# A change to a kernel

A Trainium2 kernel in raw Bass. Each change is traced through the code before it is run; then its result is given, and at the end why.

## The inputs

The reference program's inputs, by name, type and shape:

~~~text
x: float32 [6250, 128]
src: int32 [106250]
dst: int32 [106250]
edge_attr_128: float32 [106250, 128]
edge_weight: float32 [106250]
L0_gnn_W1: float32 [3, 128, 128]
L0_gnn_b1: float32 [3, 128]
L0_gnn_g1: float32 [3, 128]
L0_gnn_be1: float32 [3, 128]
L0_gnn_W2: float32 [3, 128, 128]
L0_gnn_b2: float32 [3, 128]
L0_gnn_gbn: float32 [2, 128]
L0_gnn_bbn: float32 [2, 128]
L1_gnn_W1: float32 [128, 128]
L1_gnn_b1: float32 [128]
L1_gnn_W2: float32 [128, 128]
L1_gnn_b2: float32 [128]
L2_gnn_W_l: float32 [128, 128]
L2_gnn_b_l: float32 [128]
L2_gnn_W_r: float32 [128, 128]
L2_gnn_gamma: float32 [128]
L2_gnn_beta: float32 [128]
L3_gnn_W_pool: float32 [128, 128]
L3_gnn_b_pool: float32 [128]
L3_gnn_W1_self: float32 [128, 128]
L3_gnn_W1_neigh: float32 [128, 128]
L3_gnn_b1: float32 [128]
L3_gnn_W2_self: float32 [128, 128]
L3_gnn_W2_neigh: float32 [128, 128]
L3_gnn_b2: float32 [128]
~~~

## The kernel

This version passes the check below. Parts that the changes do not touch are left out, as marked.

~~~python
import numpy as np
from contextlib import ExitStack
import concourse.bass as bass
from concourse import mybir
N = 6250
E = 106250
D = 128
GT = 8
G = 2 * -(-E // (2 * 128 * GT))
T = G * GT
EP = T * 128
GE = GT * 128
W = 128
NR = N + 150
BLK = 625
NBLK = N // BLK
# ... lines 17 to 20 left out
MAX_PASS = 0
CPIECE = 1 << 22
CROW = 32000
CJ = 640
SUBJ = 5
NSUB = 10
NPAN = 4
# ... lines 28 to 33 stand in the diff
KRS = GE - 128 + NEAR
NWP = 3
ZPARTS = 5
ZEROS_AT = {"built": 5, "dense1": (1, 2) * 5, "taken1": 5, "dense2": (1, 0) * 5, "taken2": 10,
            "dense3": (1, 0) * 5, "taken3": 5}
WEIGH_AT = {2: (0,) + (5,) * 8 + (0,), 3: (4,) * 9 + (0,), 4: (6,) * 4 + (4,) + (0,) * 5}
BN_EPS = 1e-5
NORM_EPS = 1e-12
def build_program(nc, a, out):
    F32, I32, BF16 = mybir.dt.float32, mybir.dt.int32, mybir.dt.bfloat16
    ALU, ACT, AX = mybir.AluOpType, mybir.ActivationFunctionType, mybir.AxisListType
    ctx = ExitStack()
    with ctx:
        def sb(name, shape, dt=F32):
            return ctx.enter_context(nc.sbuf_tensor(name, shape, dt))
        def sem(name):
            return ctx.enter_context(nc.semaphore(name))
# ... lines 51 to 53 left out
        counts = nc.dram_tensor("counts", [NBLK + 1, CPIECE], BF16).ap()
# ... lines 55 to 59 left out
        counts_flat = counts.rearrange("c (e o) -> (c e) o", o=1)
        X = sb("X", [128, N])
        HH = sb("HH", [128, 6400])
        AA = sb("AA", [128, 6400])
        BB = sb("BB", [128, 6400])
# ... lines 65 to 67 left out
        PAN = sb("PAN", [128, 6400])
        gbuf = [PAN[:, b * GT * D:(b + 1) * GT * D].rearrange("p (k f) -> p k f", k=GT) for b in range(2)]
        sel = [PAN[:, (2 + b) * GT * W:(3 + b) * GT * W].rearrange("p (k f) -> p k f", k=GT) for b in range(2)]
        panel = [PAN[:, :].bitcast(BF16)[:, u * SUBJ * CJ:(u + 1) * SUBJ * CJ].rearrange("p (j d) -> p j d", j=SUBJ)
                 for u in range(NPAN)]
        turned_panel = [w.rearrange("p j d -> p (j d)")[:, 0:TW] for w in panel]
        turned_tile = [w.rearrange("p (j d) -> p j d", j=SUBJ) for w in turned_panel]
        stage = [X[:, :].bitcast(BF16)[:, u * TW:(u + 1) * TW].rearrange("p (t k n) -> p t k n", t=TPB, n=TN)
# ... lines 76 to 83 left out
        src_i = sb("src_i", [128, T + 2 * GT], I32)
        dst_f = sb("dst_f", [128, T])
        src_f = sb("src_f", [128, T + 2 * GT])
        flag_i = sb("flag_i", [1, 1], I32)
        keyloc = sb("keyloc", [128, T + GT])
        ew = sb("ew", [128, T + GT])
        is_end = sb("is_end", [128, T], BF16)
        idx_slot = [sb(f"idx_slot{b}", [128, GT], I32) for b in range(2)]
        col_slot = [sb(f"col_slot{b}", [128, GT]) for b in range(2)]
        ident = sb("ident", [128, 128])
        iota = sb("iota", [128, W])
        ones = sb("ones", [128, 128])
# ... lines 96 to 101 stand in the diff
        ones_h = sb("ones_h", [128, 128], BF16)
        spare = sb("spare", [128, T])
        mask = spare[:, 0:NEAR]
        acc = [sb(f"acc{b}", [128, GT]) for b in range(2)]
        lo_f = sb("lo_f", [128, GT])
        hi_f = sb("hi_f", [128, GT])
        lo_i = sb("lo_i", [128, GT], I32)
        hi_i = sb("hi_i", [128, GT], I32)
# ... lines 110 to 112 left out
        val_slot = [sb(f"val_slot{b}", [128, GT], BF16) for b in range(2)]
# ... lines 114 to 132 left out
        scan_rows = scan_rows_flat.rearrange("p (k f) -> p k f", k=GT)
        diag = B[:, 5 * GE:6 * GE].rearrange("p (k e) -> p k e", k=GT)
        tmp = [PAN[:, 3600 + j * T:3600 + (j + 1) * T] for j in range(3)]
        dst_i, next_i, next_f = tmp[0].bitcast(I32), tmp[1].bitcast(I32), tmp[2]
        least = B[:, 2560 + 4 * T:2560 + 4 * T + G]
        far = PAN[:, 0:T - 1]
        zneed_f = PAN[0:1, 1024:1024 + G]
# ... lines 140 to 145 stand in the diff
        src_h = DEG[0:G, 2128:2128 + KRW].bitcast(I32)
        row_i = row_h[:, 128:128 + GE]
        prev_i = row_h[:, 127:127 + GE]
        key_row = DEG[0:G, 3408:3408 + KRW]
        row_pen = DEG[0:G, 4688:4688 + GE]
        in_sums = DEG[0:TN, 5728:5728 + NBLK * NBLK * TPB].rearrange("p (c j) -> p c j", c=NBLK)
        in_mat = [BB[0:TN, b * 640:b * 640 + BLK].rearrange("p (j n) -> p j n", n=TN) for b in range(2)]
        near_w, near_k, same, before, behind = (BB[0:G, j * KRW:(j + 1) * KRW] for j in range(5))
        near_i = near_k.bitcast(I32)
# ... lines 155 to 158 left out
        share_at = spare[:, :].bitcast(I32)
        share = dst_f
# ... lines 161 to 165 left out
        wpanel = [w.rearrange("p (j d) -> p j d", j=SUBJ)
                  for w in (XP2[:, :].bitcast(F32), PAN[:, 0:3200], PAN[:, 3200:6400])]
# ... lines 168 to 193 left out
        const_ready = sem("const_ready")
# ... lines 195 to 206 left out
        zeroed = sem("zeroed")
        plan_ready = sem("plan_ready")
# ... lines 209 to 214 left out
        slot_ready = sem("slot_ready")
        counted = [sem(f"counted{b}") for b in range(2)]
# ... lines 217 to 219 left out
        panel_in = [sem(f"panel_in{u}") for u in range(NPAN)]
        panel_used = sem("panel_used")
# ... lines 222 to 231 left out
        scale_full = sem("scale_full")
        scale_kept = sem("scale_kept")
        near_in = sem("near_in")
        blank_out = sem("blank_out")
        blanked = [sem(f"blanked{c}") for c in range(NBLK)]
        shares_blank = sem("shares_blank")
        share_rows_out = sem("share_rows_out")
        kw_in = [sem(f"kw_in{b}") for b in range(2)]
        kw_used = sem("kw_used")
        share_ready = sem("share_ready")
        shares_out = sem("shares_out")
        wpanel_in = [sem(f"wpanel_in{u}") for u in range(NWP)]
        wpanel_used = sem("wpanel_used")
        unit_chain = sem("unit_chain")
        unit_rows = sem("unit_rows")
        unit_full = sem("unit_full")
        unit_kept = sem("unit_kept")
        dense_full = sem("dense_full")
        dense_taken = sem("dense_taken")
        rows_split = sem("rows_split")
# ... lines 252 to 290 left out
        def cols(i, b):
            return bass.ds(i * (2 * BLK) + b * BLK, BLK)
        def tiles(i, b, ahead=0):
            return bass.ds(i * (2 * GT) + (b + ahead) * GT, GT)
        def bc(col, n):
            return col.to_broadcast([128, n])
# ... lines 297 to 299 left out
        def pool_gather(pool, q, source):
            for g in range(G):
# ... lines 302 to 305 left out
                for k in range(GT):
                    t = g * GT + k
                    nc.gpsimd.indirect_dma_start(
                        out=gbuf[g % 2][:, k, :], out_offset=None, in_=source,
                        in_offset=bass.IndirectOffsetOnAxis(ap=src_i[:, t:t + 1], axis=0),
# ... lines 311 to 315 left out
        def piece(of, c):
            return of[bass.ds(c, 1), 0:128 * CROW].rearrange("a (p f) -> (a p) f", p=128)
        def load_panel(eng, n, of, i, b, s, also=None):
            u = b * NSUB + s
            need = i * (2 * NSUB) + (NBLK * NSUB * n + u + 1)
            if also is not None:
                need = eng.snap(need, min_val=1, max_val=NBLK * NSUB * (n + 1))
                eng.wait_ge(also, need)
            eng.wait_ge(panel_used, need)
            eng.dma_start(panel[u % NPAN].rearrange("p j d -> p (j d)"),
                          piece(of, i * 2 + b)[:, s * SUBJ * CJ:(s + 1) * SUBJ * CJ]).then_inc(panel_in[u % NPAN], 16)
        def sp_turned_panels(sp, n):
            with sp.Fori(0, NBLK // 2) as i:
                for b in range(2):
                    for s in range(NSUB):
                        u = b * NSUB + s
                        sp.wait_ge(panel_used, i * (2 * NSUB) + (NBLK * NSUB * n + u + 1))
                        sp.dma_start(turned_panel[u % NPAN],
                                     turned[bass.ds(i * 2 + b, 1), :, s * TW:(s + 1) * TW].rearrange("a p f -> (a p) f")
                                     ).then_inc(panel_in[u % NPAN], 16)
        def sp_panels(sp, n, of, also=None):
            with sp.Fori(0, NBLK // 2) as i:
                for b in range(2):
                    for s in range(NSUB):
                        load_panel(sp, n, of, i, b, s, also)
        def pe_dense(pe, n, turns=False, degrees=False, scales=False, own=True, taken=None):
            taken = (dense_taken, NBLK * n + 1) if taken is None else taken
            uses = 2 * NSUB // NPAN
            with pe.Fori(0, NBLK // 2) as i:
                for b in range(2):
# ... lines 346 to 362 left out
                    for s in range(NSUB):
                        u = b * NSUB + s
                        pe.wait_ge(xp_ready, NBLK * n + s + 1)
                        pe.wait_ge(panel_in[u % NPAN], i * (16 * uses) + 16 * (uses * (NBLK // 2) * n + u // NPAN + 1))
                        for j in range(SUBJ):
                            for part in range(3):
                                for h, (lo, w) in enumerate(((0, HALF), (HALF, BLK - HALF))):
                                    last = nc.tensor.matmul(dense_ps[b][h], xpart[part][0:TN, s * SUBJ + j, :],
                                                            (turned_tile if scales else panel)[u % NPAN]
                                                            [0:TN, j, lo:lo + w],
                                                            start=(s == 0 and j == 0 and part == 0),
                                                            stop=(not own and s == NSUB - 1 and j == SUBJ - 1
                                                                  and part == 2))
                        for t in range(TPB if turns else 0):
                            m = (u * TPB + t) % 4
                            pe.wait_ge(turn_taken, i * (2 * NSUB * TPB) + (u * TPB + t + 1))
                            for j in range(SUBJ):
                                last = nc.tensor.transpose(turn_ps[m][0:TN, j, 0:TN],
                                                           panel[u % NPAN][0:TN, j, t * TN:(t + 1) * TN],
                                                           ident_h[0:TN, 0:TN])
                            last.then_inc(turn_full, 1)
                        if not turns:
                            last.then_inc(panel_used, 1)
                    for t in range(TPB if own else 0):
                        h, lo = (0, t * TN) if t < 3 else (1, t * TN - HALF)
                        for part in range(3):
                            last = nc.tensor.matmul(
                                dense_ps[b][h][:, lo:lo + TN],
                                xpart[part][0:TN, bass.ds(i * (2 * TPB) + (b * TPB + t), 1), :]
# ... lines 392 to 395 left out
        def keep_dense(act, n, i, b):
            act.wait_ge(dense_full, NBLK * n + i * 2 + (b + 1))
            for h, (lo, w) in enumerate(((0, HALF), (HALF, BLK - HALF))):
                at = bass.ds(i * (2 * BLK) + (b * BLK + lo), w)
# ... lines 400 to 447 left out
        def zero_piece(act, c):
            zeros = SSB[:, 0:1000].bitcast(BF16).unsqueeze(1).to_broadcast([128, CROW // 2000, 2000])
            act.dma_start(counts[c:c + 1, 0:128 * CROW].rearrange("a (p r f) -> (a p) r f", p=128, f=2000),
                          zeros).then_inc(zero_out[c % 2], 16)
        def act_zero(act):
            for c in range(NBLK):
                act.wait_ge(zero_out[c % 2], 16 * (c // 2 + 1))
                act.sem_inc(zeroed, 1)
                if c + 1 < NBLK:
                    zero_piece(act, c + 1)
        def act_build(act):
            act_zero(act)
            act.wait_ge(plan_ready, 2)
# ... lines 461 to 465 left out
            def groups_done(i, b):
                need = act.value_load(gneed_i[0:1, bass.ds(i * 2 + b, 1)], min_val=1, max_val=G)
                act.wait_ge(built, need)
            def turn_panel(i, b, s):
                u = b * NSUB + s
                if not isinstance(i, int) or u >= NTURN:
                    act.wait_ge(turned_out[u % NTURN], i * (16 * 2 * NSUB // NTURN) + 16 * (u // NTURN))
                for t in range(TPB):
                    m = (u * TPB + t) % 4
                    act.wait_ge(turn_full, i * (2 * NSUB * TPB) + (u * TPB + t + 1))
                    nc.scalar.activation(stage[u % NTURN][0:TN, t, :, :], turn_ps[m][0:TN, :, 0:TN], ACT.Copy,
                                         accum_out=in_sums[:, s, bass.ds(i * (2 * TPB) + (b * TPB + t), 1)]
                                         ).then_inc(turn_taken, 1)
                act.sem_inc(panel_used, 1)
                act.wait_ge(turn_taken, i * (2 * NSUB * TPB) + (u * TPB + TPB + 4))
                act.dma_start(turned[s:s + 1, :, bass.ds(i * (2 * TW) + b * TW, TW)].rearrange("a p f -> (a p) f"),
                              stage[u % NTURN].rearrange("p t k n -> p (t k n)")).then_inc(turned_out[u % NTURN], 16)
            def chunk(i, b):
                groups_done(i, b)
                loads(i, b, range(NPAN))
                for s in range(NSUB):
                    turn_panel(i, b, s)
                    if s + NPAN < NSUB:
                        loads(i, b, (s + NPAN,))
# ... lines 490 to 493 left out
            with act.Fori(1, NBLK // 2) as i:
# ... lines 495 to 501 left out
        def sp_build(sp, late_loads):
            def keys_in(i, b):
                sp.wait_ge(kr_used, i * 2 + (b + 1))
                row = key_rows[bass.ds(i * 2 + b, 1), 1:1 + KRS]
# ... lines 506 to 510 left out
            sp.dma_start(blank.rearrange("p (m f) -> p m f", m=8),
                         SSB[:, 0:800].unsqueeze(1).to_broadcast([128, 8, 800])).then_inc(blank_out, 16)
            for at in (0, EP + 128):
                sp.dma_start(share_rows[0:1, at:at + 128], SSB[0:1, 0:128]).then_inc(share_rows_out, 16)
            with sp.Fori(1, G // 2) as i:
                for b in range(2):
                    keys_in(i, b)
        def pool_build(pool):
# ... lines 519 to 535 stand in the diff
                pool.wait_ge(share_ready, g + 1)
# ... lines 537 to 542 stand in the diff
        places = [0]
        def placed_after(dve, ins):
            places[0] += 1
            ins.then_inc(place_chain, 1)
            dve.wait_ge(place_chain, places[0])
        def divided(dve, tmp, of, by, shift):
            tmp_i = tmp[2].bitcast(I32)
            placed_after(dve, nc.vector.tensor_scalar(tmp_i, of, 1.0 / by, shift, ALU.mult, ALU.subtract))
            placed_after(dve, nc.vector.tensor_copy(tmp[0], tmp_i))
            placed_after(dve, nc.vector.scalar_tensor_tensor(out=tmp[1], in0=tmp[0], scalar=-float(by), in1=of,
                                                     op0=ALU.mult, op1=ALU.add))
            placed_after(dve, nc.vector.scalar_tensor_tensor(out=tmp[0], in0=tmp[1], scalar=float(by), in1=tmp[0],
                                                     op0=ALU.is_ge, op1=ALU.add))
            placed_after(dve, nc.vector.scalar_tensor_tensor(out=tmp[1], in0=tmp[0], scalar=-float(by), in1=of,
                                                     op0=ALU.mult, op1=ALU.add))
        def dve_places(dve):
            divided(dve, tmp, dst_f[:, :], BLK, 0.4992)
            placed_after(dve, nc.vector.tensor_scalar(hi_gap, tmp[0], float(NBLK), float(CPIECE), ALU.subtract, ALU.mult))
            placed_after(dve, nc.vector.tensor_tensor(out=lo_gap, in0=tmp[1], in1=lo_spare, op=ALU.subtract))
            divided(dve, tmp, src_f[:, 0:T], TN, 0.496)
            placed_after(dve, nc.vector.scalar_tensor_tensor(out=lo_gap, in0=tmp[0], scalar=float(CJ), in1=lo_gap,
                                                     op0=ALU.mult, op1=ALU.add))
            placed_after(dve, nc.vector.scalar_tensor_tensor(out=lo_gap, in0=tmp[1], scalar=float(CROW), in1=lo_gap,
                                                     op0=ALU.mult, op1=ALU.add))
            placed_after(dve, nc.vector.scalar_tensor_tensor(out=key_e, in0=keyloc[:, 0:T], scalar=KEYW, in1=src_f[:, 0:T],
                                                     op0=ALU.mult, op1=ALU.add))
        def dve_late_plan(dve):
            placed_after(dve, nc.vector.tensor_tensor(
                out=under, in0=base_f.unsqueeze(1).to_broadcast([1, NBLK, G]),
                in1=limits[:, :].unsqueeze(2).to_broadcast([1, NBLK, G]), op=ALU.is_lt))
# ... lines 573 to 578 stand in the diff
                                                             op0=ALU.is_lt, op1=ALU.mult))
            placed_after(dve, nc.vector.scalar_tensor_tensor(out=turn_tmp[1], in0=firsts[:, :], scalar=1000.0, in1=hi_gap,
                                                             op0=ALU.is_lt, op1=ALU.mult))
            placed_after(dve, nc.vector.tensor_tensor(out=turn_tmp[2].bitcast(I32), in0=turn_tmp[0], in1=lo_spare,
                                                      op=ALU.add))
            placed_after(dve, nc.vector.tensor_scalar(turn_tmp[0].bitcast(I32), turn_tmp[1], float(NBLK * CPIECE), None,
                                                      ALU.add))
            placed_after(dve, nc.vector.tensor_tensor(out=share_at, in0=turn_tmp[2].bitcast(I32),
                                                      in1=turn_tmp[0].bitcast(I32), op=ALU.bitwise_or))
        def share_keys(dve, backs):
            if backs:
                dve.wait_ge(back_full, NBLK * backs + 2)
            placed_after(dve, nc.vector.scalar_tensor_tensor(out=share_key, in0=keyloc[:, 0:T], scalar=KEYW,
                                                             in1=src_i[:, 0:T], op0=ALU.mult, op1=ALU.add))
        shares_begun = [0]
        def dve_shares(dve, n):
            for g in range(shares_begun[0], shares_begun[0] + n):
                b = g % 2
                dve.wait_ge(kw_in[b], 32 * (g // 2 + 1))
                for k in range(GT):
                    t = g * GT + k
                    last = nc.vector.scalar_tensor_tensor(
                        out=share_junk[k], in0=KW[b][0][:, k * 128:k * 128 + NEAR], scalar=share_key[:, t:t + 1],
                        in1=KW[b][1][:, k * 128:k * 128 + NEAR], op0=ALU.is_equal, op1=ALU.mult,
                        accum_out=share[:, t:t + 1])
# ... lines 604 to 607 left out
        def split_rows(dve, n, rows, rest, i, b, at, taken, value):
# ... lines 609 to 611 left out
            nc.vector.tensor_tensor(out=rest, in0=rows, in1=xpart[0][0:TN, at, :], op=ALU.subtract).then_inc(taken, 1)
# ... lines 613 to 615 left out
            nc.vector.tensor_tensor(out=xpart[2][0:TN, at, :], in0=rest, in1=xpart[1][0:TN, at, :],
                                    op=ALU.subtract).then_inc(xp_ready, 1)
        def dve_split(dve, r):
            with dve.Fori(0, NBLK // 2) as i:
                for b in range(2):
                    dve.wait_ge(rows_staged, NBLK * r + i * 2 + (b + 3))
                    split_rows(dve, r + 1, ST[b][0:TN, :, :], left[b][0:TN, :, :], i, b,
                               bass.ds(i * (2 * TPB) + b * TPB, TPB), ss_kept, NBLK * r + i * 2 + (b + 3))
        def dve_build(dve):
# ... lines 625 to 628 left out
            def one_group(i, b):
                at = lambda k, n: bass.ds(i * (2 * GT) + (b * GT + k), n)
                step = lambda j: i * 8 + (4 * b + j)
                dve.wait_ge(kr_in[b], i * 16 + 16)
                for k in range(GT):
                    last = nc.vector.scalar_tensor_tensor(
                        out=junk[k], in0=KR[b][:, k * 128:k * 128 + NEAR], scalar=key_e[:, at(k, 1)], in1=mask[:, :],
                        op0=ALU.is_equal, op1=ALU.mult, accum_out=acc[b][:, k:k + 1])
                last.then_inc(kr_used, 1)
                dve.wait_ge(kr_used, i * 2 + (b + 3))
                nc.vector.scalar_tensor_tensor(out=lo_f[:, :], in0=acc[b][:, :], scalar=1000.0,
                                               in1=lo_gap[:, at(0, GT)], op0=ALU.is_lt, op1=ALU.mult
                                               ).then_inc(slot_chain, 1)
                nc.vector.scalar_tensor_tensor(out=hi_f[:, :], in0=acc[b][:, :], scalar=1000.0,
                                               in1=hi_gap[:, at(0, GT)], op0=ALU.is_lt, op1=ALU.mult
                                               ).then_inc(slot_chain, 1)
                dve.wait_ge(slot_chain, step(2))
                nc.vector.tensor_tensor(out=lo_i[:, :], in0=lo_f[:, :], in1=lo_spare[:, at(0, GT)],
                                        op=ALU.add).then_inc(slot_chain, 1)
                nc.vector.tensor_scalar(hi_i[:, :], hi_f[:, :], float(NBLK * CPIECE), None, ALU.add
                                        ).then_inc(slot_chain, 1)
                dve.wait_ge(slot_chain, step(4))
                if not isinstance(i, int) or i:
                    dve.wait_ge(counted[b], i * (16 * GT))
                    dve.sem_inc(built, 1)
                nc.vector.tensor_copy(val_slot[b][:, :], acc[b][:, :])
                nc.vector.tensor_copy(firsts[:, at(0, GT)], acc[b][:, :])
                nc.vector.tensor_tensor(out=idx_slot[b][:, :], in0=lo_i[:, :], in1=hi_i[:, :],
                                        op=ALU.bitwise_or).then_inc(slot_ready, 1)
            for b in range(2):
                one_group(0, b)
            dve_late_plan(dve)
            dve.wait_ge(loaded, 16 * 5)
            for i in range(NBLK // 2):
                for b in range(2):
                    one_group(i + 1, b)
                    at = slice((2 * i + b) * TPB, (2 * i + b + 1) * TPB)
                    split_rows(dve, 0, x_rows[:, at, :], x_rows[:, at, :], i, b, at, rows_split, i * 2 + (b + 1))
            with dve.Fori(1 + NBLK // 2, G // 2) as i:
                for b in range(2):
                    one_group(i, b)
            for b in range(2):
                dve.wait_ge(counted[b], 16 * GT * (G // 2))
# ... lines 672 to 674 left out
        def dve_unit_weights(dve):
# ... lines 676 to 683 left out
            nc.vector.tensor_tensor_scan(before[:, 0:128 + GE], same[:, 0:128 + GE], near_w[:, 0:128 + GE],
                                         zero_c[0:G, :], ALU.mult, ALU.add)
            step(2, nc.vector.tensor_tensor_scan(behind[:, KRW - 2:127:-1], same[:, KRW - 1:128:-1],
                                                 near_w[:, KRW - 2:127:-1], zero_c[0:G, :], ALU.mult, ALU.add))
            step(3, nc.vector.tensor_tensor(out=before[:, inner], in0=before[:, inner], in1=behind[:, inner], op=ALU.add))
            step(4, nc.vector.tensor_tensor(out=before[:, inner], in0=before[:, inner], in1=near_w[:, inner],
                                            op=ALU.subtract))
# ... lines 691 to 705 left out
        def dve_row_sums(dve):
            dve.wait_ge(turn_taken, NBLK * NSUB * TPB + 4)
            nc.vector.tensor_reduce(out=rin[0:TN, :], in_=in_sums.rearrange("p c j -> p j c"), axis=AX.X, op=ALU.add)
# ... lines 709 to 713 left out
            with dve.Fori(0, NBLK // 2) as i:
                for b in range(2):
                    dve.wait_ge(in_kept, i * 2 + (b + 1))
                    nc.vector.tensor_tensor(
                        out=in_mat[b], in0=ident[0:TN, 0:TN].unsqueeze(1).to_broadcast([TN, TPB, TN]),
                        in1=rin[0:TN, bass.ds(i * (2 * TPB) + b * TPB, TPB)].unsqueeze(2).to_broadcast([TN, TPB, TN]),
                        op=ALU.mult).then_inc(in_diag, 1)
                    for p in range(NSUB):
                        u = b * NSUB + p
                        dve.wait_ge(panel_in[u % NPAN], i * 80 + 16 * (25 + u // NPAN + 1))
                        nc.vector.tensor_reduce(
                            out=sums[:, bass.ds(i * 2 + b, 1), p * SUBJ:(p + 1) * SUBJ].rearrange("p a j -> p (a j)"),
                            in_=panel[u % NPAN][0:TN, :, 0:BLK], axis=AX.X, op=ALU.add).then_inc(panel_summed, 1)
            dve.wait_ge(panel_summed, 2 * NBLK * NSUB + NPAN)
            nc.vector.tensor_reduce(out=rdeg[0:TN, :], in_=sums.rearrange("p c j -> p j c"), axis=AX.X, op=ALU.add)
# ... lines 729 to 733 left out
        def dve_mean(dve):
            def scale(i, b):
                nc.vector.tensor_tensor(
                    out=scale_mat[b], in0=ident[0:TN, 0:TN].unsqueeze(1).to_broadcast([TN, TPB, TN]),
                    in1=rdeg[0:TN, bass.ds(i * (2 * TPB) + b * TPB, TPB)].unsqueeze(2).to_broadcast([TN, TPB, TN]),
                    op=ALU.mult).then_inc(scale_diag, 1)
            def mean(i, b):
                dve.wait_ge(scale_kept, i * 2 + (b + 3))
                dve.wait_ge(panel_used, NPAN + NBLK * NSUB * 3 + i * (2 * NSUB) + (b + 1) * NSUB)
                for h, (lo, w) in enumerate(((0, HALF), (HALF, BLK - HALF))):
                    at = bass.ds(i * (2 * BLK) + (b * BLK + lo), w)
# ... lines 745 to 755 left out
        def dve_in_mean(dve):
            share_keys(dve, 2)
            for c in range(NBLK):
                dve_shares(dve, WEIGH_AT[4][c])
                dve.wait_ge(panel_used, NPAN + NBLK * NSUB * 4 + (c + 1) * NSUB)
# ... lines 761 to 767 left out
        def dve_weighted(dve):
            for c in range(NBLK):
                dve.wait_ge(wpanel_used, (c + 1) * NSUB)
# ... lines 771 to 834 left out
        def act_max(act):
# ... lines 836 to 846 left out
            with act.Fori(0, G // 2 - 1) as i:
# ... lines 848 to 854 left out
        def invert(dve, array, floor, n, i=None):
            part = array[:, 0:N] if i is None else array[:, bass.ds(i * CHUNK, CHUNK)]
# ... lines 857 to 866 left out
        def dve_max(dve, q, clears):
            nc.vector.memset(A[:, :], 0.0).then_inc(pass_clear, 1)
            placed_after(dve, nc.vector.scalar_tensor_tensor(out=keyloc[:, 0:T], in0=keyloc[:, 0:T], scalar=1.0,
                                                             in1=is_end[:, :], op0=ALU.add, op1=ALU.mult))
            placed_after(dve, nc.vector.tensor_scalar(keyloc[:, 0:T], keyloc[:, 0:T], 1.0, None, ALU.subtract))
            dve.wait_ge(pass_clear, clears)
            with dve.Fori(0, G // 2) as i:
                for b in range(2):
                    base = dve.value_load(base_i[0:1, bass.ds(i * 2 + b, 1)], min_val=0, max_val=N)
                    at = lambda k, n: bass.ds(i * (2 * GT) + (b * GT + k), n)
# ... lines 877 to 879 left out
                    nc.vector.tensor_tensor_scan(scan[b], pen[b], msg_ps[b], scan[1 - b][:, GE - 1:GE],
                                                 ALU.add, ALU.max).then_inc(scanned, 1)
                    nc.vector.tensor_tensor(
                        out=sel[b][:, :, :], in0=iota[:, :].unsqueeze(1).to_broadcast([128, GT, W]),
                        in1=keyloc[:, at(0, GT)].unsqueeze(2).to_broadcast([128, GT, W]),
# ... lines 885 to 887 left out
                    nc.vector.tensor_tensor(out=A[:, bass.ds(base, W)], in0=A[:, bass.ds(base, W)],
                                            in1=agg_ps[b], op=ALU.add).then_inc(placed, 1)
            dve.wait_ge(placed, 2 + G * (q + 1))
        def sp_max(sp):
            with sp.Fori(0, G // 2) as i:
                for b in range(2):
                    sp.wait_ge(scanned, i * 2 + (b + 1))
                    sp.dma_start(pen[b], start_penalty[bass.ds(i * 2 + b, 1), :].to_broadcast([128, GE])
                                 ).then_inc(pen_in[b], 16)
        def block_matmul(ps, left, src, i, b, start, stop):
            nc.tensor.matmul(ps[:, 0:512], left, src[:, bass.ds(i * (2 * BLK) + b * BLK, 512)],
                             start=start, stop=stop)
            return nc.tensor.matmul(ps[:, 512:BLK], left,
                                    src[:, bass.ds(i * (2 * BLK) + (b * BLK + 512), BLK - 512)],
                                    start=start, stop=stop)
        def pe_linear(pe, n, terms, after_src=None, free=None):
            with pe.Fori(0, NBLK // 2) as i:
# ... lines 905 to 914 left out
        def act_linear(act, n, func, bias, dst):
            with act.Fori(0, NBLK // 2) as i:
# ... lines 917 to 919 left out
        def in_pairs(eng, block_of, row_of):
# ... lines 921 to 925 left out
            with eng.Fori(1, NBLK // 2 - 1) as i:
# ... lines 927 to 948 left out
        def act_affine(act, m, src, dst=None, ss=None):
            act.wait_ge(bn_coef, m + 1)
            if ss is None:
                with act.Fori(0, NBLK // 2) as i:
# ... lines 953 to 962 left out
        def dve_stats(dve, n, s, src):
            with dve.Fori(0, NBLK // 2) as i:
                for b in range(2):
                    dve.wait_ge(lin_taken, NBLK * n + i * 2 + (b + 3))
                    for h, (lo, w) in enumerate(((0, 313), (313, 312))):
                        nc.vector.bn_stats(stats[:, bass.ds(i * 4 + (2 * b + h), 1), :].rearrange("p a s -> p (a s)"),
                                           src[:, bass.ds(i * (2 * BLK) + (b * BLK + lo), w)]
                                           ).then_inc(stats_done, 1)
        def dve_batchnorm(dve, m, gamma, beta):
# ... lines 972 to 977 left out
            nc.vector.tensor_tensor(out=cf[:, 4:5], in0=vec[beta], in1=cf[:, 2:3],
                                    op=ALU.subtract).then_inc(bn_coef, 1)
# ... lines 980 to 989 left out
        def pe_rows(pe, r):
            with pe.Fori(0, NBLK // 2) as i:
# ... lines 992 to 1000 left out
        def sp_keep_rows(sp, r):
            with sp.Fori(0, NBLK // 2) as i:
                for b in range(2):
                    sp.wait_ge(rows_staged, NBLK * r + i * 2 + (b + 3))
                    sp.dma_start(h_rows[0:TN, bass.ds(i * (2 * TPB) + b * TPB, TPB), :], ST[b][0:TN, :, :]
                                 ).then_inc(rows_out[b], 16)
        def load_wpanel(sp, u):
            c, p = divmod(u, NSUB)
            sp.dma_start(wpanel[u % NWP].rearrange("p j d -> p (j d)"),
                         piece(shares, c)[:, p * SUBJ * CJ:(p + 1) * SUBJ * CJ]).then_inc(wpanel_in[u % NWP], 16)
        def sp_first_wpanels(sp):
            sp.wait_ge(shares_out, 16 * T)
            sp.wait_ge(summed, G + 2)
            for u in range(NWP):
                load_wpanel(sp, u)
        def sp_wpanels(sp):
            for u in range(NWP, NBLK * NSUB):
                sp.wait_ge(wpanel_used, u - NWP + 1)
                load_wpanel(sp, u)
        def sp_rows(sp, r, where):
            with sp.Fori(0, NBLK // 2) as i:
# ... lines 1022 to 1025 left out
        def dve_rownorm(dve, k, r, term, after, twice=False, by_length=False, pieces=None):
            def add(i, b):
# ... lines 1028 to 1031 left out
                elif twice:
                    ins = nc.vector.scalar_tensor_tensor(out=SS[b][:, :], in0=X[:, cols(i, b)], scalar=2.0,
                                                         in1=term[:, cols(i, b)], op0=ALU.mult, op1=ALU.add)
                else:
                    ins = nc.vector.tensor_tensor(out=SS[b][:, :], in0=X[:, cols(i, b)],
                                                  in1=term[:, cols(i, b)], op=ALU.add)
                ins.then_inc(ss_ready, 1)
            def normalize(i, b):
# ... lines 1040 to 1047 left out
                if by_length:
# ... lines 1049 to 1053 left out
                    last = nc.vector.tensor_tensor(out=var, in0=var, in1=mean, op=ALU.add)
# ... lines 1055 to 1067 left out
                for j in range(TPB):
# ... lines 1069 to 1072 left out
                    else:
                        last = nc.vector.tensor_scalar(ST[b][0:TN, j, :], row, row_mv[0:TN, b, j, 0:1],
                                                       row_sd[0:TN, b, j:j + 1], ALU.subtract, ALU.mult)
                last.then_inc(rows_staged, 1)
                if pieces is not None:
                    done = (pieces - 2) * NBLK + i * 2 + (b + 1)
                    dve.wait_ge(rows_staged, NBLK * r + i * 2 + (b + 3))
                    split_rows(dve, pieces, ST[b][0:TN, :, :], left[b][0:TN, :, :], i, b,
                               bass.ds(i * (2 * TPB) + b * TPB, TPB), rows_split, done)
            in_pairs(dve, add, normalize)
        def act_rownorm(act, k, r, into=None, by_length=False):
            def root(i, b):
                act.wait_ge(row_var, NBLK * k + i * 2 + (b + 1))
                nc.scalar.activation(row_sd[0:TN, b, :], row_mv[0:TN, b, :, 1], ACT.Sqrt,
                                     bias=zero_c[0:TN, :] if by_length else eps_bn[0:TN, :],
                                     scale=float(D) if by_length else 1.0).then_inc(row_rooted, 1)
# ... lines 1089 to 1103 left out
        def act_squares(act):
            with act.Fori(0, NBLK // 2) as i:
# ... lines 1106 to 1108 left out
            with act.Fori(0, NBLK // 2) as i:
# ... lines 1110 to 1113 left out
        def pe_squares(pe):
            with pe.Fori(0, NBLK // 2) as i:
# ... lines 1116 to 1120 left out
        def dve_unit(dve):
            with dve.Fori(0, NBLK // 2) as i:
# ... lines 1123 to 1133 left out
        def dve_times(dve, dst, other, op, tell, after=None):
            with dve.Fori(0, NBLK // 2) as i:
# ... lines 1136 to 1140 left out
        def dve_keep(dve, r):
            with dve.Fori(0, NBLK // 2) as i:
# ... lines 1143 to 1151 left out
        def pool_general(pool, n, source):
            slots = pool.alloc_register(f"general_slots{n}")
            pool.reg_mov(slots, 3 * T * n + 3)
            with pool.Fori(0, T // 2) as i:
                for b in range(2):
                    pool.wait_ge(general_slots, pool.snap(slots, min_val=3, max_val=21 * T))
                    pool.reg_add(slots, slots, 3)
                    nc.gpsimd.indirect_dma_start(
                        out=gbuf[b][:, 0, :], out_offset=None, in_=source,
                        in_offset=bass.IndirectOffsetOnAxis(ap=idx_slot[b][:, 0:1], axis=0),
                    ).then_inc(gathered[b], 16)
        def pe_general(pe, n):
            with pe.Fori(0, T // 2) as i:
# ... lines 1165 to 1170 left out
        def dve_general(dve, n, keys, index, scale=None, extra=None, extra_cols=None, maximum=False,
# ... lines 1172 to 1179 left out
            with dve.Fori(0, T // 2) as i:
                for b in range(2):
                    t = bass.ds(i * 2 + b, 1)
                    nc.vector.tensor_copy(idx_slot[b][:, 0:1], index[:, t]).then_inc(general_slots, 1)
# ... lines 1184 to 1189 left out
                    with dve.Fori(0, 128) as e:
                        key = dve.value_load(keys[0:1, bass.ds(i * 256 + e + b * 128, 1)], min_val=0, max_val=N)
                        col = bass.ds(key, 1)
                        nc.vector.tensor_tensor(out=A[:, col], in0=A[:, col], in1=agg_ps[b][:, bass.ds(e, 1)],
                                                op=ALU.max if maximum else ALU.add)
                        if extra is not None:
                            nc.vector.tensor_tensor(out=extra[:, col], in0=extra[:, col],
                                                    in1=extra_ps[b][:, bass.ds(e, 1)], op=ALU.add)
# ... lines 1198 to 1208 left out
        def load_flag(eng):
            eng.wait_ge(flag_ready, 1)
            flag[eng] = eng.snap(eng.value_load(flag_i[0:1, 0:1], min_val=0, max_val=1))
        flag = {}
        @block.sync
        def _(sp):
# ... lines 1215 to 1227 left out
            def usual(sp):
# ... lines 1229 to 1231 left out
                for u in range(NTURN):
                    sp.wait_ge(turned_out[u], 16 * NBLK * NSUB // NTURN)
                sp.dma_start(X[:, :], a["x_t"]).then_inc(loaded, 16)
                sp_panels(sp, 1, counts, also=panel_summed)
                sp.wait_ge(panel_summed, 2 * NBLK * NSUB + NPAN)
# ... lines 1237 to 1239 left out
            def general(sp):
                late_loads()
                sp.dma_start(X[:, :], a["x_t"]).then_inc(loaded, 16)
# ... lines 1243 to 1256 left out
        def _(pool):
            nc.gpsimd.memset(ident[:, :], 1.0).then_inc(const_ready, 1)
            nc.gpsimd.iota(iota[:, :], pattern=[[1, W]], base=0, channel_multiplier=0,
                           allow_small_or_imprecise_dtypes=True).then_inc(const_ready, 1)
            nc.gpsimd.memset(mask[:, 0:127], 1024.0).then_inc(const_ready, 1)
            nc.gpsimd.memset(mask[:, 127:NEAR], 1.0).then_inc(const_ready, 1)
            nc.gpsimd.iota(limits[:, :], pattern=[[BLK, NBLK]], base=BLK, channel_multiplier=0,
# ... lines 1264 to 1270 stand in the diff
            load_flag(pool)
            either(pool, lambda: pool_build(pool), lambda: pool_general(pool, 0, a["x"]))
            with pool.If(flag[pool] != 0):
                for q in (1, 2):
                    rows_written(pool, q)
                    pool_general(pool, q, table)
            rows_written(pool, 3)
# ... lines 1278 to 1292 left out
        def _(act):
# ... lines 1294 to 1313 left out
            act_rownorm(act, 0, 2, into=X)
# ... lines 1315 to 1318 left out
            act_rownorm(act, 1, 3, into=X)
# ... lines 1320 to 1324 left out
            act_rownorm(act, 2, 4, into=X)
# ... lines 1326 to 1333 left out
        def _(dve):
# ... lines 1335 to 1339 left out
            dve.sem_inc(panel_summed, NBLK * NSUB + NPAN)
            dve.sem_inc(panel_used, NPAN)
# ... lines 1342 to 1354 left out
            link(dve, nc.vector.tensor_reduce(out=least, in_=dst_f[:, :].rearrange("p (g k) -> p g k", k=GT),
                                              axis=AX.X, op=ALU.min))
            link(dve, nc.vector.tensor_reduce(out=most, in_=dst_f[:, :].rearrange("p (g k) -> p g k", k=GT),
                                              axis=AX.X, op=ALU.max))
            dve.sem_inc(lohi_done, 1)
            link(dve, nc.vector.tensor_tensor(out=row_pen, in0=row_i, in1=prev_i, op=ALU.is_lt))
            link(dve, nc.vector.tensor_reduce(out=lohi[0:G, 2:3], in_=row_pen, axis=AX.X, op=ALU.add))
            dve.wait_ge(lohi_ps, 1)
            link(dve, nc.vector.tensor_reduce(out=lohi[0:G, 1:2], in_=PS[0:G, 128:256], axis=AX.X, op=ALU.max))
            link(dve, nc.vector.tensor_reduce(out=lohi[0:G, 0:1], in_=PS[0:G, 0:128], axis=AX.X, op=ALU.min))
            dve.sem_inc(lohi_done, 1)
            link(dve, nc.vector.tensor_scalar(key_row, row_h, lohi[0:G, 0:1], KEYW, ALU.subtract, ALU.mult))
            link(dve, nc.vector.tensor_tensor(out=key_row, in0=key_row, in1=src_h, op=ALU.add))
            dve.sem_inc(key_done, 1)
            link(dve, nc.vector.tensor_tensor(out=lohi[0:G, 3:4], in0=lohi[0:G, 1:2], in1=lohi[0:G, 0:1],
                                              op=ALU.subtract))
            link(dve, nc.vector.tensor_scalar(lohi[0:G, 3:4], lohi[0:G, 3:4], float(W), lohi[0:G, 2:3],
                                              ALU.is_ge, ALU.add))
            link(dve, nc.vector.tensor_tensor(out=far, in0=dst_f[:, 1:T], in1=dst_f[:, 0:T - 1], op=ALU.is_equal))
            link(dve, nc.vector.scalar_tensor_tensor(out=far, in0=dst_f[:, 0:T - 1], scalar=float(N), in1=far,
                                                     op0=ALU.is_lt, op1=ALU.mult))
            link(dve, nc.vector.tensor_reduce(out=long_seg[:, :], in_=far, axis=AX.X, op=ALU.max))
# ... lines 1377 to 1381 left out
            link(dve, nc.vector.tensor_scalar(row_pen, row_pen, 1.0, BIG, ALU.subtract, ALU.mult))
# ... lines 1383 to 1390 left out
            link(dve, nc.vector.tensor_tensor(
                out=beyond, in0=zneed_f.unsqueeze(2).to_broadcast([1, G, NBLK]),
                in1=limits[:, :].unsqueeze(1).to_broadcast([1, G, NBLK]), op=ALU.is_ge))
            link(dve, nc.vector.tensor_reduce(out=zneed_f, in_=beyond, axis=AX.X, op=ALU.add))
            link(dve, nc.vector.tensor_scalar(zneed_i[:, :], zneed_f, 1.0, float(NBLK), ALU.add, ALU.min))
            dve.sem_inc(plan_ready, 1)
            link(dve, nc.vector.tensor_tensor(
                out=keyloc[:, 0:T].rearrange("p (g k) -> p g k", k=GT),
                in0=dst_f[:, :].rearrange("p (g k) -> p g k", k=GT),
                in1=PS[:, 512:512 + G].unsqueeze(2).to_broadcast([128, G, GT]), op=ALU.subtract))
            link(dve, nc.vector.tensor_copy(base_f, PS[0:1, 512:512 + G]))
            clears = 0
            for m in range(3):
# ... lines 1404 to 1415 left out
                with dve.Else():
# ... lines 1417 to 1421 left out
                    dve_general(dve, m, a["dst_flat"], src_i, extra=DEG if m == 0 else None, start=A if m else X)
# ... lines 1423 to 1466 left out
            def general_weighted():
                dve_general(dve, 6, a["dst_flat"], src_i, scale=ew)
                nc.vector.tensor_tensor(out=A[:, 0:N], in0=A[:, 0:N], in1=WS[:, 0:N], op=ALU.mult)
                dve.drain()
                dve_times(dve, A, DEG, ALU.mult, lin_src)
            either(dve, lambda: dve_weighted(dve), general_weighted)
            dve.wait_ge(ss_kept, 5 * NBLK + 2)
# ... lines 1474 to 1480 stand in the diff
            pe.wait_ge(lohi_done, 2)
            nc.tensor.matmul(PS[:, 512:512 + G], lohi[0:G, 0:1].to_broadcast([G, 128]), ident[0:G, 0:G],
                             start=True, stop=True)
            nc.tensor.matmul(PS[:, 512 + G:512 + 2 * G], lohi[0:G, 1:2].to_broadcast([G, 128]), ident[0:G, 0:G],
                             start=True, stop=True).then_inc(base_ps, 1)
            pe.wait_ge(lohi_done, 3)
            nc.tensor.matmul(PS[0:1, 1024:1025], lohi[0:G, 3:4], ones[0:G, 0:1], start=True, stop=False)
# ... lines 1488 to 1511 left out
            pe_linear(pe, 8, [("L2_W_l", A), ("L2_W_r", X)], after_src=(lin_src, 3 * NBLK), free=(lin_src, 4 * NBLK))
            pe_rownorm(pe, 2, 4, kept=4)
            pe_linear_rows(pe, 9, 5, "L3_W_pool", X)
            either(pe, lambda: pe_max(pe, MAX_PASS), lambda: pe_general(pe, 5))
            pe_linear(pe, 10, [("L3_W1_self", X), ("L3_W1_neigh", A)], after_src=(lin_src, 4 * NBLK))
# ... lines 1517 to 1537 left out
def kernel(**inputs):
# ... lines 1539 to 1556 left out
    arrays = {
# ... lines 1558 to 1570 left out
        "weights": np.ascontiguousarray(np.stack(
            [pick(n, m).T if t else pick(n, m) for n, m, t in WEIGHTS.values()], axis=1)),
        "vectors": np.ascontiguousarray(np.stack([pick(n, m) for n, m in VECTORS.values()], axis=1)),
# ... lines 1574 to 1580 left out
~~~

## The check

Each version is built for the chip and then run in the instruction-level simulator with its race detector on. The run must end, and the outputs must be finite and agree with the reference within bounds. A version can fail by a data race, a semaphore race, a deadlock, NaN or inf, wrong values, a read of memory that it has not written, or a refusal by the build. The simulator fills memory that was never written with NaN and refuses most reads of bytes that still belong to an earlier tile.

## Change 1, to the kernel above

~~~diff
--- before.py
+++ after.py
@@ -28,6 +28,7 @@
 HALF = 375
 TW = SUBJ * BLK
 NTURN = 4
+LAG = 5
 KEYW = 8192.0
 KRW = GE + 256
 NEAR = 255
@@ -96,6 +97,7 @@
         base_i = sb("base_i", [1, G], I32)
         zneed_i = sb("zneed_i", [1, G], I32)
         gneed_i = sb("gneed_i", [1, NBLK], I32)
+        pneed_i = sb("pneed_i", [1, G], I32)
         gneed_f = sb("gneed_f", [1, NBLK])
         limits = sb("limits", [1, NBLK])
         ident_h = sb("ident_h", [128, 128], BF16)
@@ -140,6 +142,9 @@
         base_f = PAN[0:1, 1280:1280 + G]
         beyond = PAN[0:1, 2048:2048 + NBLK * G].rearrange("p (g c) -> p g c", c=NBLK)
         under = PAN[0:1, 2048:2048 + NBLK * G].rearrange("p (c g) -> p c g", g=G)
+        group_no = PAN[0:1, 1536:1536 + G]
+        pneed_f = PAN[0:1, 1664:1664 + G]
+        since = PAN[0:1, 2048:2048 + NBLK * G].rearrange("p (g c) -> p g c", c=NBLK)
         most = B[:, 2560 + 4 * T + G:2560 + 4 * T + 2 * G]
         key_i = DEG[:, 0:T + 2 * GT].bitcast(I32)
         row_h = DEG[0:G, 848:848 + KRW].bitcast(I32)
@@ -519,17 +524,26 @@
             pool.wait_ge(plan_ready, 1)
             group = pool.alloc_register("count_group")
             pool.reg_mov(group, 1)
-            with pool.Fori(0, G // 2) as i:
-                for b in range(2):
-                    g = pool.snap(group, min_val=1, max_val=G)
-                    need = pool.value_load(zneed_i[0:1, bass.ds(i * 2 + b, 1)], min_val=1, max_val=NBLK)
-                    pool.wait_ge(zeroed, need)
-                    pool.wait_ge(slot_ready, g)
-                    pool.reg_add(group, group, 1)
-                    for k in range(GT):
-                        nc.gpsimd.indirect_dma_start(
-                            out=counts_flat, out_offset=bass.IndirectOffsetOnAxis(ap=idx_slot[b][:, k:k + 1], axis=0),
-                            in_=val_slot[b][:, k:k + 1], in_offset=None).then_inc(counted[b], 16)
+            def one_group(i, b, behind):
+                g = pool.snap(group, min_val=1, max_val=G)
+                need = pool.value_load(zneed_i[0:1, bass.ds(i * 2 + b, 1)], min_val=1, max_val=NBLK)
+                pool.wait_ge(zeroed, need)
+                if behind:
+                    panels = pool.value_load(pneed_i[0:1, bass.ds(i * 2 + b, 1)], min_val=NPAN,
+                                             max_val=NPAN + NBLK * NSUB)
+                    pool.wait_ge(panel_used, panels)
+                pool.wait_ge(slot_ready, g)
+                pool.reg_add(group, group, 1)
+                for k in range(GT):
+                    nc.gpsimd.indirect_dma_start(
+                        out=counts_flat, out_offset=bass.IndirectOffsetOnAxis(ap=idx_slot[b][:, k:k + 1], axis=0),
+                        in_=val_slot[b][:, k:k + 1], in_offset=None).then_inc(counted[b], 16)
+            for b in range(2):
+                one_group(0, b, False)
+            pool.wait_ge(plan_ready, 2)
+            with pool.Fori(1, G // 2) as i:
+                for b in range(2):
+                    one_group(i, b, True)
         def pool_shares(pool):
             need = pool.value_load(zneed_i[0:1, 0:1], min_val=1, max_val=NBLK)
             for g in range(G):
@@ -537,6 +551,8 @@
                 pool.wait_ge(shares_blank, need)
                 need = pool.value_load(zneed_i[0:1, min(g + 1, G - 1):min(g + 1, G - 1) + 1], min_val=1, max_val=NBLK)
                 for t in range(g * GT, (g + 1) * GT):
+                    if t > 1:
+                        pool.wait_ge(shares_out, 16 * (t - 1))
                     nc.gpsimd.indirect_dma_start(
                         out=shares_flat, out_offset=bass.IndirectOffsetOnAxis(ap=share_at[:, t:t + 1], axis=0),
                         in_=share[:, t:t + 1], in_offset=None).then_inc(shares_out, 16)
@@ -573,6 +589,12 @@
             placed_after(dve, nc.vector.tensor_reduce(out=gneed_f[:, :], in_=under, axis=AX.X, op=ALU.add))
             placed_after(dve, nc.vector.tensor_scalar(gneed_i[:, :], gneed_f[:, :], 1.0, None, ALU.max))
             placed_after(dve, nc.vector.tensor_copy(ident_h[:, :], ident[:, :]))
+            placed_after(dve, nc.vector.tensor_tensor(
+                out=since, in0=group_no.unsqueeze(2).to_broadcast([1, G, NBLK]),
+                in1=gneed_f[:, :].unsqueeze(1).to_broadcast([1, G, NBLK]), op=ALU.subtract))
+            placed_after(dve, nc.vector.tensor_scalar(since, since, 0.0, float(NSUB), ALU.max, ALU.min))
+            placed_after(dve, nc.vector.tensor_reduce(out=pneed_f, in_=since, axis=AX.X, op=ALU.add))
+            placed_after(dve, nc.vector.tensor_scalar(pneed_i[:, :], pneed_f, float(NPAN), None, ALU.add))
             dve.sem_inc(plan_ready, 1)
         def dve_share_places(dve):
             placed_after(dve, nc.vector.scalar_tensor_tensor(out=turn_tmp[0], in0=firsts[:, :], scalar=1000.0, in1=lo_gap,
@@ -1264,7 +1286,9 @@
                            allow_small_or_imprecise_dtypes=True).then_inc(const_ready, 1)
             nc.gpsimd.iota(lo_spare, pattern=[[128, T]], base=1 << 20, channel_multiplier=1,
                            allow_small_or_imprecise_dtypes=True).then_inc(const_ready, 1)
-            pool.wait_ge(const_ready, 6)
+            nc.gpsimd.iota(group_no, pattern=[[1, G]], base=-LAG, channel_multiplier=0,
+                           allow_small_or_imprecise_dtypes=True).then_inc(const_ready, 1)
+            pool.wait_ge(const_ready, 7)
             nc.gpsimd.affine_select(out=ident[:, :], in_=ident[:, :], compare_op=ALU.is_equal, fill=0.0, base=0,
                                     pattern=[[-1, 128]], channel_multiplier=1).then_inc(const_ready, 1)
             nc.gpsimd.memset(X[:, :].bitcast(BF16)[:, 0:NTURN * TW], 0.0).then_inc(stage_ready, 1)
@@ -1474,7 +1498,7 @@
             dve_rownorm(dve, 4, 7, A, after=(lin_taken, 11 * NBLK + 2))
         @block.tensor
         def _(pe):
-            pe.wait_ge(const_ready, 7)
+            pe.wait_ge(const_ready, 8)
             pe.wait_ge(lohi_done, 1)
             nc.tensor.transpose(PS[0:G, 0:128], least, ident[:, :])
             nc.tensor.transpose(PS[0:G, 128:256], most, ident[:, :]).then_inc(lohi_ps, 1)
~~~

### Trace

1. The hunks in order.
 - Hunk 1: constant `LAG = 5`.
 - Hunk 2: new SBUF tensor `pneed_i`, [1, G] int32.
 - Hunk 3: views `group_no` (PAN row 0, columns 1536 on), `pneed_f` (1664 on), `since` (2048 on).
 - Hunk 4: `pool_build` peels groups 0 and 1, waits `plan_ready` 2, then each later group also waits on `panel_used`.
 - Hunk 5: `pool_shares` waits `shares_out` at `16 * (t - 1)` before scatter t, for t > 1.
 - Hunk 6: four DVE instructions in `dve_late_plan` fill `pneed_i`.
 - Hunk 7: a GpSimd iota into `group_no`; Pool's `const_ready` wait goes from 6 to 7.
 - Hunk 8: PE's `const_ready` wait goes from 7 to 8.

2. Sizes. 106250 / 2048 rounds up to 52, so G = 104, T = 832, EP = 106496, GE = 1024. `pneed_i` adds 416 bytes per partition. The total cannot be formed because allocations are left out; the growth is small.

3. Do the new views overlap live bytes? In PAN, `far` takes 0..830, `zneed_f` 1024..1127, `base_f` 1280..1383, `group_no` 1536..1639, `pneed_f` 1664..1767, `since` 2048..3087, and `tmp` 3600..6095. `since` shares its bytes with `beyond` and `under`. `beyond` is consumed through `link` before `plan_ready` 1. `under` is consumed by the reduction into `gneed_f`, whose `placed_after` waits for completion. The overlap is only with dead data.

4. Can a panel load overwrite `group_no` too early? Panel 0 covers PAN columns 0..1599 and panel 1 covers 1600..3199. ACT loads them after `act.wait_ge(plan_ready, 2)`, and the second `plan_ready` increment follows the last new `placed_after`. Closed.

5. Is the iota visible to DVE? Pool's seven counted instructions before its wait are the ident memset, iota, two mask memsets, `limits`, `lo_spare` and `group_no`. The wait for 7 is therefore the exact total, and `affine_select` brings 8. PE waits 8, then increments `lohi_ps`, and DVE has `dve.wait_ge(lohi_ps, 1)` long before `dve_late_plan`. That chain orders the write before the read. Whether another engine waits on `const_ready` directly is in left-out lines.

6. Legality and values of the plan. `since[g, c] = (g - 5) - gneed_f[c]`, shapes [1, 104, 10] on both broadcasts. The in-place `tensor_scalar` clips to 0..10, the reduction sums over c, and 4 is added. All values are small integers in fp32, and the result lies in 4..104, inside `min_val=NPAN, max_val=NPAN + NBLK * NSUB`. Each step waits on `place_chain`. All operands sit in SBUF on partition 0. Closed.

7. Can the `panel_used` wait deadlock? Suppose Pool stands at group g. Groups 0..g-1 have been issued and can complete. DVE's group g+1 waits `counted` for groups of its parity up to g-1, which is met, so `built` reaches g. Pool asks for panels only from chunks with `gneed_c` < g - 5. `groups_done` for those chunks needs `built` at most g - 6, already available. ACT can turn all ten of their panels.

8. Middle trip. Take about 60 nodes per group, so `gneed_0` is about 11. At g = 17 the need is 4 + 1 = 5: one panel turned. PE needs `xp_ready` 1 for s = 0, given after DVE's group 2. For s = 9 it needs 10, given after group 11. At g = 26 the need is 4 + 10 from chunk 0, plus a contribution from chunk 1 if its need is below 21. DVE has passed group 11 in each case. At g = 103, chunk 9 has `gneed` 104 and contributes 0. Lines 490 to 501 of ACT are left out; the printed parts show no cycle.

9. First trips and `plan_ready`. DVE runs groups 0 and 1 with no wait on `counted`, then `dve_late_plan`. Pool serves groups 0 and 1 with need `zeroed` only and then waits 2. DVE does not need Pool for the second increment. No cycle.

10. Is `panel_used` a clean semaphore for Pool? DVE adds 4 at the start, before `plan_ready` 2. ACT adds one per panel from a single in-order stream, after its own `plan_ready` wait. PE adds to it only in later dense passes (`if not turns`). A Pool wait for 4 + k is met by DVE's 4 and ACT's first k. Closed.

11. The new wait in `pool_shares`. Lines: `if t > 1: pool.wait_ge(shares_out, 16 * (t - 1))`, then a scatter `.then_inc(shares_out, 16)`. Trace t = 0: issued. t = 1: issued with no wait. t = 2: wait for 16 while scatters 0 and 1 are both in flight, 32 increments outstanding. Which ones bring 16? Scatter 0's sixteen, or scatter 1's sixteen, or some of each.

12. Does queue order settle it? Both scatters leave the Pool queue. The Trainium skill's page on DMA says that DMAs through one engine or queue are not ordered in completion, that each engine posts its own increments, and that two DMAs in flight on one semaphore can let a wait pass before the earlier has landed. It asks for one semaphore per in-flight slot. So the wait for 16 does not identify scatter 0.

13. Middle and last trip. At t = 416 scatters 0..415 have been issued, total 6656, and the wait asks 6640. Scatter 415, just issued, may supply part of it while an earlier one is incomplete. At t = 831 the total issued is 13296 and the wait asks 13280: the same ambiguity. Only t = 0 and 1 escape.

14. Does another wait in the loop drain the earlier scatters? `share_ready` is g + 1 from DVE, `shares_blank` concerns blanking; neither depends on `shares_out` in the printed lines. Within a group there is nothing between k and k + 1 but the new wait. The previous form had a single printed wait, `sp.wait_ge(shares_out, 16 * T)`, the full total, which only one set of increments can meet.

15. Comparison with other DMA waits. `counted[b]` is split by parity, and DVE's `i * (16 * GT)` is exactly all that was issued on that semaphore. `panel_in[u % NPAN]`, `turned_out[u % NTURN]`, `kw_in[b]`, `wpanel_in[u % NWP]` and `gathered[b]` are each one per slot. `shares_out` alone now has a partial wait with two DMAs in flight.

16. Does the ambiguity touch data? The scatters read different columns of `share`, and no buffer is reused on the strength of this wait. Final values stay right, and no deadlock follows because 16(t-1) is below what was issued. The fault lies in the semaphore itself.

17. Weighing. Hunks 1 to 4 and 6 to 8 close on the printed lines; the riskiest of them, the `panel_used` wait, closes by `built` reaching g. The partial `shares_out` wait occurs from t = 2 on every schedule, and increments of two unordered DMAs can meet it. The forecast is a semaphore race reported there, with the reservation that a detector treating one Pool queue as ordered would let it pass.

Verdict before the run: it fails with a semaphore race (chance of passing: 29 in 100).

### Result

The version failed with a semaphore race.

~~~text
SemaphoreRace: Pool (I-1670) waits for semaphore $170 shares_out >= 16, which can be met by Pool (I-1664) (incremented it to 16) and also by Pool (I-1667) (incremented it to 32): on hardware the wait may pass after either.
~~~

## Trying a fix

Steps 11 and 12 found it: I-1670 is the wait of scatter 2 for `shares_out >= 16`, and I-1664 and I-1667 are scatters 0 and 1. A repair must count neighbouring scatters apart; one semaphore per parity of `t` keeps two in flight.

~~~diff
--- before.py
+++ after.py
@@ -245,5 +245,5 @@
         kw_used = sem("kw_used")
         share_ready = sem("share_ready")
-        shares_out = sem("shares_out")
+        shares_out = [sem(f"shares_out{b}") for b in range(2)]
         wpanel_in = [sem(f"wpanel_in{u}") for u in range(NWP)]
         wpanel_used = sem("wpanel_used")
@@ -553,8 +553,8 @@
                 for t in range(g * GT, (g + 1) * GT):
                     if t > 1:
-                        pool.wait_ge(shares_out, 16 * (t - 1))
+                        pool.wait_ge(shares_out[t % 2], 16 * (t // 2))
                     nc.gpsimd.indirect_dma_start(
                         out=shares_flat, out_offset=bass.IndirectOffsetOnAxis(ap=share_at[:, t:t + 1], axis=0),
-                        in_=share[:, t:t + 1], in_offset=None).then_inc(shares_out, 16)
+                        in_=share[:, t:t + 1], in_offset=None).then_inc(shares_out[t % 2], 16)
         places = [0]
         def placed_after(dve, ins):
@@ -1032,5 +1032,6 @@
                          piece(shares, c)[:, p * SUBJ * CJ:(p + 1) * SUBJ * CJ]).then_inc(wpanel_in[u % NWP], 16)
         def sp_first_wpanels(sp):
-            sp.wait_ge(shares_out, 16 * T)
+            for b in range(2):
+                sp.wait_ge(shares_out[b], 16 * (T // 2))
             sp.wait_ge(summed, G + 2)
             for u in range(NWP):
~~~

Before scatter t its parity's semaphore has been given exactly 16 * (t // 2), so the wait needs every increment issued there, and the next is issued after it. T is 832, so SP's two waits for 6656 are full totals. New risks: one more semaphore, a left-out use of `shares_out` that would now meet a list, and a later fault that the stop hid. The printed lines show no such use, so a pass is likely. Chance of passing: 86 in 100.

The patched version passed the check.

The pass bears out the cause in the simulator; the patched version was not run on a chip. The patch cures the fault: each wait now asks the full total issued on its semaphore. It keeps the pacing and up to two scatters in flight, and costs one more semaphore. The repair did not have to count neighbouring scatters apart: a wait for `16 * t` on the one semaphore would also ask the full total, but it would leave one scatter in flight; that form was not run. No run tested a hunk alone, so the pass does not show that the `panel_used` wait or the longer `const_ready` wait is needed.

## Why change 1 failed

The deciding rule is on the Trainium skill's DMA page: with two DMAs in flight on one semaphore, a partial count does not say which has landed. Before the change the scatters were safe because SP's printed wait asked the full `16 * T`, which only all of them together can give.

On a chip the early pass could let scatter 0 lag. No buffer is reused on this wait, though, and SP still waited for the full total before reading `shares`.

The trace in hindsight. Step 12 decided it: one queue does not order the increments of two DMAs in flight on one semaphore. Step 9 is false in "with need `zeroed` only": Pool also runs `pool.wait_ge(slot_ready, g)` for groups 0 and 1. The finding does not depend on it, since DVE fills both slots before `dve_late_plan`. Step 15's "`shares_out` alone" rests on left-out lines, and so does part of step 8, where ACT's loop is not printed. The result settles step 17's reservation, that a detector might treat one Pool queue as ordered. The patched version keeps the `panel_used` wait, which settles in the simulator the deadlock doubt of steps 7 to 9.

To carry over. When a pacing wait is added to a stream of DMAs on one semaphore, compare the count asked with the total issued so far. If less is asked than issued, and the DMAs not counted are ordered neither after the wait nor after the counted ones, different DMAs can meet it. One semaphore per in-flight slot then cures it, and so does a wait for the full total.
